# A change to a kernel

A Trainium2 kernel in Tile for eight cores. Each change is traced through the code before it is run; then its result is given, and at the end why.

## The inputs

From the reference program:

~~~python
kernel_name = 'mk_seq_postln_d1_jaxref_r4_6c9aba'
~~~

The reference program's inputs, by name, type and shape, before any split over the cores:

~~~text
L0_attn_x: bfloat16 [1, 4096, 256]
L0_attn_Wq: bfloat16 [256, 256]
L0_attn_bq: bfloat16 [256]
L0_attn_Wk: bfloat16 [256, 64]
L0_attn_bk: bfloat16 [64]
L0_attn_Wv: bfloat16 [256, 64]
L0_attn_bv: bfloat16 [64]
L0_attn_Wo: bfloat16 [256, 256]
L0_attn_bo: bfloat16 [256]
L0_ffn_W_r: bfloat16 [256, 256]
L0_ffn_W_k: bfloat16 [256, 256]
L0_ffn_W_v: bfloat16 [256, 256]
L0_ffn_mu_r: bfloat16 [256]
L0_ffn_mu_k: bfloat16 [256]
~~~

## The kernel

This version passes the check below.

~~~python
import itertools
from concourse import bass, mybir
from concourse.libnrt import PhysicalAddress, get_dma_mask_from_physical, logical_to_physical_core_id
from concourse.masks import make_identity
BF = mybir.dt.bfloat16
F32 = mybir.dt.float32
ACT = mybir.ActivationFunctionType
ALU = mybir.AluOpType
ENG = mybir.EngineType
NEG = -(2.0**100)
WARM = [21, 3]
ORDER = """
bias Q2 bias K0 Q2 Q1 K0 K1 Q1 K0 V2 K0 Q3 K0 K0 Q3 S02 K1 S00 V2 S02 K1 V2 V1 K1 V3 K1 X1 V0 S00 V1
S01 V3 X3 V0 K1 Q4 S01 V0 S12 Q4 X0 Q0 mu S12 S10 Q0 X4 mu mu A1 X2 wk0 S10 wk0 wk1 SH wk1 A1 SH S11
wr0 wr0 S31 wr1 S11 wr1 A0 A1 A0 S22 A1 A1 A2 S22 A0 Y1 A0 S31 Y1 A0 Y1 Y0 Y1 A2 S32 Y1 Y0 A2 Y1 S32
S20 Y1 Y1 A2 A2 Y0 S20 Y1 S21 Y0 Y2 Y0 Y1 S21 S30 Y1 Y0 Y0 Y0 S30 A3 Y0 Y2 Y0 A3 Y2 Y0 k1 Y2 A3 Y2
k1 A4 Y2 A3 Y2 k1 Y2 A3 r1 A4 Y2 Y3 A4 r1 Y3 Y2 Y3 A4 Y2 A4 Y3 Y4 r2 Y4 Y3 Y4 r2 Y3 k2 Y3 Y4 Y3 v1
Y4 k2 Y3 Y4 k2 Y3 Y4 v1 v2 Y4 Y3 v2 r3 Y4 v2 v1 k3 r3 v1 Y4 v2 k3 Y4 v1 k3 r4 v1 v2 v1 v2 k4 r4 v2
v1 v3 send1 k4 v2 k4 send2 v3 v4 v3 v4 v4 v3 v3 v4 v3 v4 v3 v4 v4 v3 send3 v4 send4
"""
def input_shard_spec():
    return {}
def kernel(tc, ins, outs):
    nc = tc.nc
    x = ins["L0_attn_x"]
    out = outs[0]
    groups = [list(range(8))]
    with (
        tc.sbuf_pool(name="const", bufs=1) as cp,
        tc.sbuf_pool(name="work", bufs=2) as wp,
        tc.psum_pool(name="ps_s", bufs=2) as ps_s,
        tc.psum_pool(name="ps_o", bufs=1) as ps_o,
        tc.psum_pool(name="ps_a", bufs=3) as ps_a,
        tc.manual_schedule(engines={ENG.PE, ENG.Activation, ENG.DVE, ENG.Pool}),
    ):
        braw = cp.tile([1, 320], BF, name="braw")
        brow = cp.tile([128, 384], BF, name="brow")
        x_sb = cp.tile([128, 5, 256], BF, name="x_sb")
        wq = cp.tile([128, 2, 256], BF, name="wq")
        wk = cp.tile([128, 2, 64], BF, name="wk")
        wv = cp.tile([128, 2, 64], BF, name="wv")
        wo = cp.tile([128, 2, 256], BF, name="wo")
        wrT = cp.tile([128, 2, 256], BF, name="wrT")
        wkT = cp.tile([128, 2, 256], BF, name="wkT")
        wvT = cp.tile([128, 2, 256], BF, name="wvT")
        bv = cp.tile([128, 64], BF, name="bv")
        bo = cp.tile([128, 256], BF, name="bo")
        xb = cp.tile([128, 5, 256], F32, name="xb")
        cols = cp.tile([128, 3], F32, name="cols")
        vm = cp.tile([16, 128], BF, name="vm")
        junk = cp.tile([128, 128], BF, name="junk")
        dummy = cp.tile([128, 1], F32, name="dummy")
        ident = cp.tile([128, 128], BF, name="ident")
        row0 = cp.tile([128, 128], BF, name="row0")
        nhalf = cp.tile([128, 1], F32, name="nhalf")
        gm = cp.tile([128, 4], F32, name="gm")
        mm = cp.tile([128, 64], BF, name="mm")
        mx = cp.tile([128, 64], BF, name="mx")
        lm = cp.tile([128, 2, 128], BF, name="lm")
        lx = cp.tile([128, 2, 128], BF, name="lx")
        tbl = cp.tile([128, 2, 8], F32, name="tbl")
        core = cp.tile([128, 2], F32, name="core")
        wk2 = cp.tile([128, 2, 4, 2, 16], BF, name="wk2")
        wq2 = cp.tile([128, 2, 2, 4, 32], BF, name="wq2")
        xT = cp.tile([128, 2, 640], BF, name="xT")
        kr = cp.tile([128, 640], BF, name="kr")
        k4 = cp.tile([128, 4, 640], BF, name="k4")
        qT = cp.tile([128, 2, 514], BF, name="qT")
        vv = cp.tile([128, 9, 4, 32], BF, name="vv")
        vx = cp.tile([128, 4, 2, 4, 32], BF, name="vx")
        starts = [0, 128, 256, 384, 512, 64, 192, 320, 448]
        muc = cp.tile([128, 8], F32, name="muc")
        rl = cp.tile([128, 5, 16], F32, name="rl")
        o_sb = cp.tile([128, 5, 256], BF, name="o_sb")
        zT = cp.tile([128, 2, 514], BF, name="zT")
        z_sb = cp.tile([128, 5, 256], BF, name="z_sb")
        mine = cp.tile([128, 4, 256], BF, name="mine")
        every = cp.tile([128, 7, 4, 256], BF, name="every")
        outv = out[0].rearrange("(r t p) f -> t p r f", r=8, t=4)
        def kxn(ap):
            return ap.rearrange("(o p) n -> p o n", p=128)
        def xrows(start, n):
            return x[0, bass.ds(start, n), :].rearrange("(t p) c -> p t c", p=128)
        pid = nc.sync.partition_id()
        nc.scalar.dma_start(wk[:], kxn(ins["L0_attn_Wk"][:, :]))
        nc.scalar.dma_start(wq[:], kxn(ins["L0_attn_Wq"][:, :]))
        nc.sync.dma_start_transpose(xT[:, :, 0:128], x[0, bass.ds((pid * 512 + 3968) % 4096, 128), :])
        nc.sync.dma_start_transpose(xT[:, :, 128:384], x[0, bass.ds(pid * 512, 256), :])
        nc.sync.dma_start_transpose(xT[:, :, 384:640], x[0, bass.ds(pid * 512 + 256, 256), :])
        nc.scalar.dma_start(wv[:], kxn(ins["L0_attn_Wv"][:, :]))
        nc.scalar.dma_start(bv[:], ins["L0_attn_bv"][:].partition_broadcast(128))
        nc.sync.dma_start(x_sb[:, 1:5, :], xrows(pid * 512, 512))
        nc.sync.dma_start(x_sb[0:1, 0, :], x[0, bass.ds((pid * 512 + 4095) % 4096, 1), :])
        for e in range(2):
            for jj in range(2):
                nc.sync.dma_start(wo[64 * jj : 64 * jj + 64, e, :],
                                  ins["L0_attn_Wo"].rearrange("(g j e d) n -> j e g d n", g=4, j=2, e=2)[jj, e])
        nc.sync.dma_start_transpose(wkT[:], ins["L0_ffn_W_k"][:, :])
        nc.sync.dma_start_transpose(wrT[:], ins["L0_ffn_W_r"][:, :])
        nc.sync.dma_start_transpose(wvT[:], ins["L0_ffn_W_v"][:, :])
        nc.gpsimd.dma_start(braw[:, 0:256], ins["L0_attn_bq"][:].unsqueeze(0))
        nc.gpsimd.dma_start(braw[:, 256:320], ins["L0_attn_bk"][:].unsqueeze(0))
        nc.vector.memset(junk[:], 0.0)
        nc.scalar.activation(dummy[:], junk[:, 0:1], ACT.Exp)
        nc.vector.memset(ident[:], 0.0)
        nc.vector.memset(mm[:], 0.0)
        nc.gpsimd.affine_select(out=ident[:], in_=ident[:], compare_op=ALU.not_equal, fill=1.0,
                                base=0, pattern=[[-1, 128]], channel_multiplier=1)
        for hf in range(2):
            rows = slice(64 * hf, 64 * hf + 64)
            nc.gpsimd.affine_select(out=mm[rows, :], in_=mm[rows, :], compare_op=ALU.is_ge, fill=NEG,
                                    base=0, pattern=[[1, 64]], channel_multiplier=-1)
        nc.vector.memset(brow[:], 0.0)
        nc.vector.memset(row0[:], 0.0)
        nc.vector.memset(row0[0:1, :], 1.0)
        nc.vector.memset(lm[:], 0.0)
        nc.vector.memset(tbl[:], 0.0)
        nc.vector.memset(tbl[:, 0, 0:1], 1.0)
        nc.vector.memset(tbl[:, 1, 1:8], 1.0)
        nc.vector.memset(nhalf[:], -0.5)
        nc.vector.memset(vv[:, :, :, 16:32], 1.0)
        nc.vector.memset(vm[:], 0.0)
        nc.vector.memset(vx[0:64, :, 1], 0.0)
        nc.vector.memset(vx[64:128, :, 0], 0.0)
        for e in range(2):
            nc.vector.tensor_copy(wk2[:, :, :, e, :], wk[:].rearrange("p o (g d) -> p o g d", g=4))
        for o in range(2):
            nc.vector.tensor_copy(wq2[:, o].rearrange("p j g r -> p g j r"),
                                  wq[:, o, :].rearrange("p (g j r) -> p g j r", g=4, j=2))
        nc.vector.tensor_copy(brow[0:1, 256:384].rearrange("a (g e d) -> a g e d", g=4, e=2),
                              braw[:, 256:320].rearrange("a (g d) -> a g d", g=4).unsqueeze(2).to_broadcast([1, 4, 2, 16]))
        nc.vector.tensor_copy(brow[0:1, 0:256].rearrange("a (j g r) -> a g j r", j=2, g=4),
                              braw[:, 0:256].rearrange("a (g j r) -> a g j r", g=4, j=2))
        ppid = nc.gpsimd.partition_id()
        nc.gpsimd.tensor_copy(core[:], tbl[:, :, bass.ds(ppid, 1)].rearrange("p a b -> p (a b)"))
        nc.gpsimd.dma_start(bo[:], ins["L0_attn_bo"][:].partition_broadcast(128))
        nc.gpsimd.dma_start(vm[0:2, :], ins["L0_ffn_mu_r"][:].rearrange("(o p) -> o p", p=128))
        nc.gpsimd.dma_start(vm[2:4, :], ins["L0_ffn_mu_k"][:].rearrange("(o p) -> o p", p=128))
        def part(shape, dtype=F32):
            return ps_a.tile([128] + shape, dtype, name="part", tag="a")
        def masks():
            for hf in range(2):
                rows = slice(64 * hf, 64 * hf + 64)
                idr = ident[rows, 64 * hf : 64 * hf + 64]
                nc.vector.tensor_copy(lm[rows, :, 64:128], idr.unsqueeze(1).to_broadcast([64, 2, 64]))
                nc.vector.tensor_copy(lx[rows].rearrange("p a (b c) -> p (a b) c", b=2),
                                      idr.unsqueeze(1).to_broadcast([64, 4, 64]))
            nc.vector.tensor_reduce(gm[:], ident[:].rearrange("p (h i d) -> p i h d", h=2, i=4), axis=mybir.AxisListType.XY,
                                    op=ALU.add)
            nc.vector.tensor_scalar(mx[:], mm[:], -1.0, NEG, op0=ALU.mult, op1=ALU.add)
            for hf in range(2):
                nc.vector.memset(lm[64 * hf : 64 * hf + 1, :, 64:128], 0.0)
                nc.vector.memset(mm[64 * hf : 64 * hf + 1, :], NEG)
            for hf in range(2):
                row = slice(64 * hf, 64 * hf + 1)
                nc.gpsimd.tensor_copy(lm[row, 1, 0:64], core[row, 0:1].to_broadcast([1, 64]))
                nc.gpsimd.tensor_copy(lx[row, 1, :].rearrange("p (b c) -> p b c", b=2)[:, :, 1:64],
                                      core[row, 0:1].unsqueeze(1).to_broadcast([1, 2, 63]))
        probs = {}
        keep = {}
        def copy(eng, dst, src):
            if eng == "v":
                nc.vector.tensor_copy(dst, src)
            else:
                nc.scalar.copy(dst, src)
        def warm():
            ps = ps_o.tile([128, 2, 256], F32, name="warm_ps", tag="o")
            for n in WARM:
                for _ in range(n):
                    nc.tensor.matmul(ps[:, 0, :], lhsT=junk[:], rhs=junk[:, 0:1].to_broadcast([128, 256]), start=True,
                                     stop=True)
                yield
        def bias_columns():
            pc = part([3])
            for i in range(3):
                nc.tensor.matmul(pc[:, i : i + 1], lhsT=brow[:, 128 * i : 128 * i + 128], rhs=row0[:, 0:1],
                                 start=(i == 0), stop=(i == 2), skip_group_check=True)
            yield
            nc.vector.tensor_copy(cols[:], pc[:])
        def mu_columns():
            pc = part([16], BF)
            nc.tensor.transpose(pc[:], vm[:], ident[0:16, 0:16])
            yield
            nc.vector.tensor_copy(muc[:, 0:4], pc[:, 0:4])
            yield
            nc.vector.tensor_scalar(muc[:, 4:8], muc[:, 0:4], -1.0, 1.0, op0=ALU.mult, op1=ALU.add)
        def kproj(t0, t1, eng):
            c0, c1 = 128 * t0, 128 * t1
            pk = part([c1 - c0])
            for o in range(2):
                nc.tensor.matmul(pk[:], lhsT=wk2[:, o].rearrange("p g e d -> p (g e d)"), rhs=xT[:, o, c0:c1],
                                 start=(o == 0), stop=(o == 1))
            yield
            copy(eng, kr[:, c0:c1], pk[:])
            for i in range(4):
                yield
                nc.vector.tensor_scalar(k4[:, i, c0:c1], kr[:, c0:c1], cols[:, 2:3], gm[:, i : i + 1], op0=ALU.add,
                                        op1=ALU.mult)
        def qproj(t, eng):
            n = 1 if t == 0 else 128
            q0 = 127 if t == 0 else 128 * t
            d0 = 512 if t == 0 else q0 - 128
            pq = part([2, 128])
            for jj in range(2):
                for o in range(2):
                    nc.tensor.matmul(pq[:, jj, 0:n], lhsT=wq2[:, o, jj].rearrange("p g r -> p (g r)"),
                                     rhs=xT[:, o, q0 : q0 + n], start=(jj == 0 and o == 0), stop=(jj == 1 and o == 1),
                                     skip_group_check=True)
            yield
            for jj in range(2):
                if eng == "v":
                    nc.vector.tensor_scalar(qT[:, jj, d0 : d0 + n], pq[:, jj, 0:n], cols[:, jj : jj + 1], None, op0=ALU.add)
                else:
                    nc.scalar.activation(qT[:, jj, d0 : d0 + n], pq[:, jj, 0:n], ACT.Identity, bias=cols[:, jj : jj + 1])
        def vproj(w0, w1):
            pv = part([4, 64])
            for w in range(w0, w1):
                for o in range(2):
                    nc.tensor.matmul(pv[:, w - w0, :], lhsT=xT[:, o, starts[w] : starts[w] + 128], rhs=wv[:, o, :],
                                     start=(w == w0 and o == 0), stop=(w == w1 - 1 and o == 1), skip_group_check=True)
            yield
            n = w1 - w0
            nc.vector.tensor_tensor(vv[:, w0:w1, :, 0:16], pv[:, 0:n, :].rearrange("p w (g d) -> p w g d", g=4),
                                    bv[:].rearrange("p (g d) -> p g d", g=4).unsqueeze(1).to_broadcast([128, n, 4, 16]),
                                    op=ALU.add)
            e1 = min(w1, 4)
            if w0 < e1:
                yield
                for par in range(2):
                    q = slice(64 * par, 64 * par + 64)
                    nc.gpsimd.tensor_copy(vx[q, w0:e1, par], vv[q, w0:e1])
        def scores(p, kind):
            s = ps_s.tile([128, 1024], F32, name="s", tag="s")
            if kind == 2:
                l, m = lx[:, 1 if p == 0 else 0, :], mx
            else:
                l, m = lm[:, 1 if p + kind == 0 else 0, :], mm
            for hf in range(2):
                rows = slice(64 * hf, 64 * hf + 64)
                for par in range(2) if kind == 2 else (None,):
                    c = slice(0, 128) if par is None else slice(64 * par, 64 * par + 64)
                    nc.tensor.matmul(s[c, 512 * hf : 512 * hf + 512], lhsT=l[rows, c],
                                     rhs=m[rows, :].unsqueeze(1).to_broadcast([64, 8, 64]),
                                     start=True, stop=False, skip_group_check=True)
            for i in range(4):
                for hf in range(2):
                    rows = slice(64 * hf, 64 * hf + 64)
                    c = 512 * hf + 128 * i
                    for par in range(2) if kind == 2 else (kind,):
                        b = 2 * p + par
                        if kind == 2:
                            dst, k0, n = s[64 * par : 64 * par + 64, c : c + 128], 64 * b, 64
                        else:
                            dst, k0, n = s[:, c : c + 128], 64 + 64 * b, 128
                        nc.tensor.matmul(dst, lhsT=k4[rows, i, k0 : k0 + n], rhs=qT[rows, :, 64 * b : 64 * b + 64],
                                         start=False, stop=(i == 3), skip_group_check=True)
            yield
            pr = wp.tile([128, 1024], BF, name=f"p{kind}", tag=f"p{kind}")
            nc.scalar.activation(pr[:], s[:], ACT.Exp, scale=0.25)
            probs[p, kind] = pr
        def scores_halo():
            s = ps_s.tile([128, 2, 512], F32, name="s", tag="s")
            for i in range(4):
                for hf in range(2):
                    rows = slice(64 * hf, 64 * hf + 64)
                    nc.tensor.matmul(s[:, hf, 2 * i : 2 * i + 2], lhsT=k4[rows, i, 0:128], rhs=qT[rows, :, 512:513],
                                     start=(i == 0), stop=(i == 3), skip_group_check=True)
            yield
            ph = cp.tile([128, 2, 8], BF, name="ph")
            nc.scalar.activation(ph[:], s[:, :, 0:8], ACT.Exp, scale=0.25)
            probs["halo"] = ph
        def rows_of(t):
            return 1 if t == 0 else 128
        def attend(t, eng):
            n = rows_of(t)
            po = ps_o.tile([128, 2, 256], F32, name="po", tag="o")
            if t == 0:
                for g in range(4):
                    c = 4 * (g % 2)
                    nc.tensor.matmul(po[32 * g : 32 * g + 32, 0, 0:4], lhsT=vv[:, 0, g, :],
                                     rhs=probs["halo"][:, g // 2, c : c + 4], start=True, stop=True, skip_group_check=True)
            else:
                p = t - 1
                for par in range(2):
                    win = (5 + p) if par == 0 else p + 1
                    for lhs, pr in ((vv[:, win], probs[p, par]), (vx[:, p, par], probs[p, 2])):
                        for g in range(4):
                            nc.tensor.matmul(po[32 * g : 32 * g + 32, par, :], lhsT=lhs[:, g, :],
                                             rhs=pr[:, 256 * g : 256 * g + 256], start=(par == 0 and lhs is not None and pr is probs[p, 0]),
                                             stop=(par == 1 and pr is probs[p, 2]), skip_group_check=True)
            yield
            a, m = (1, 1) if t == 0 else (2, 64)
            oT = wp.tile([128, 4, 2, 64], BF, name="oT", tag="oT")
            copy(eng, oT[:, :, 0:a, 0:m].rearrange("p f a q -> p a f q"),
                 po[:, 0:a, 0 : 4 * m].rearrange("p a (f q) -> p a f q", f=4))
            yield
            pt = part([16, 32], BF)
            for f in range(4):
                nc.tensor.transpose(pt[0:n, 4 * f : 4 * f + 4, :].rearrange("p g d -> p (g d)"),
                                    oT[:, f].rearrange("p a q -> p (a q)")[:, 0:n], ident[:])
            yield
            nc.vector.reciprocal(rl[0:n, t, :], pt[0:n, :, 16])
            yield
            nc.vector.tensor_tensor(o_sb[0:n, t, :].rearrange("p (h d) -> p h d", h=16), pt[0:n, :, 0:16],
                                    rl[0:n, t, :].unsqueeze(2).to_broadcast([n, 16, 16]), op=ALU.mult)
        def layernorm(dst, src, n, tag):
            st = cp.tile([128, 6], F32, name=f"st{tag}")
            mv = cp.tile([128, 2], F32, name=f"mv{tag}")
            ve = cp.tile([128, 2], F32, name=f"ve{tag}")
            nc.vector.bn_stats(st[0:n, :], src)
            yield
            nc.vector.bn_aggr(mv[0:n, :], st[0:n, :])
            yield
            nc.vector.tensor_scalar(ve[0:n, 1:2], mv[0:n, 1:2], 1e-5, None, op0=ALU.add)
            yield
            nc.gpsimd.tensor_tensor(ve[0:n, 0:1], ve[0:n, 1:2], nhalf[0:n, :], op=ALU.pow)
            yield
            nc.vector.tensor_scalar(dst, src, mv[0:n, 0:1], ve[0:n, 0:1], op0=ALU.subtract, op1=ALU.mult)
        def residual(t):
            n = rows_of(t)
            nc.gpsimd.tensor_tensor(xb[0:n, t, :], x_sb[0:n, t, :], bo[0:n, :], op=ALU.add)
            yield
        def project(t, eng):
            n = rows_of(t)
            pt = part([2, 128], BF)
            for o in range(2):
                nc.tensor.transpose(pt[:, o, 0:n], o_sb[0:n, t, 128 * o : 128 * o + 128], ident[0:n, 0:n])
            yield
            oT = cp.tile([128, 2, 128], BF, name=f"oTn{t}")
            copy(eng, oT[:, :, 0:n], pt[:, :, 0:n])
            yield
            y = part([256])
            for o in range(2):
                nc.tensor.matmul(y[0:n, :], lhsT=oT[:, o, 0:n], rhs=wo[:, o, :], start=(o == 0), stop=(o == 1))
            yield
            ys = cp.tile([128, 256], F32, name=f"ys{t}")
            nc.vector.tensor_tensor(ys[0:n, :], y[0:n, :], xb[0:n, t, :], op=ALU.add)
            yield
            yield from layernorm(z_sb[0:n, t, :], ys[0:n, :], n, f"z{t}")
            yield
            pz = part([2, 128], BF)
            for o in range(2):
                nc.tensor.transpose(pz[:, o, 0:n], z_sb[0:n, t, 128 * o : 128 * o + 128], ident[0:n, 0:n])
            yield
            if t == 0:
                nc.vector.tensor_scalar(zT[:, :, 0:1], pz[:, :, 0:1], core[:, 1:2], None, op0=ALU.mult)
            else:
                copy(eng, zT[:, :, 128 * t - 127 : 128 * t + 1], pz[:])
        wT = {}
        def ffn_scale(name, s):
            ws = cp.tile([128, 2, 256], BF, name=f"w{name}T{s}")
            wT[name, s] = ws
            for co in range(2):
                c = 4 * s + (0 if name == "r" else 2) + co
                nc.vector.tensor_scalar(ws[:, co, :], (wrT if name == "r" else wkT)[:, co, :], muc[:, c : c + 1], None,
                                        op0=ALU.mult)
                yield
        def zs(t, s, o):
            c = 128 * t - 127 - s
            return zT[:, o, c : c + 128]
        def ffn_k(t):
            pk = part([2, 128])
            for m in range(2):
                for s in range(2):
                    for o in range(2):
                        nc.tensor.matmul(pk[:, m, :], lhsT=wT["k", s][:, o, 128 * m : 128 * m + 128], rhs=zs(t, s, o),
                                         start=(m == 0 and s == 0 and o == 0), stop=(m == 1 and s == 1 and o == 1),
                                         skip_group_check=True)
            yield
            kl = cp.tile([128, 2, 128], BF, name=f"kl{t}")
            nc.scalar.activation(kl[:], pk[:], ACT.Relu, scale=0.5**0.5)
            yield
            ka = cp.tile([128, 2, 128], BF, name=f"ka{t}")
            nc.vector.tensor_tensor(ka[:], kl[:], kl[:], op=ALU.mult)
            keep["ka", t] = ka
        def ffn_r(t):
            pr = part([256])
            for s in range(2):
                for o in range(2):
                    nc.tensor.matmul(pr[:], lhsT=zs(t, s, o), rhs=wT["r", s][:, o, :],
                                     start=(s == 0 and o == 0), stop=(s == 1 and o == 1))
            yield
            th = cp.tile([128, 256], F32, name=f"th{t}")
            nc.scalar.activation(th[:], pr[:], ACT.Tanh, scale=0.5)
            keep["th", t] = th
        def ffn_v(t, eng):
            ka = keep["ka", t]
            pv = part([256])
            for m in range(2):
                nc.tensor.matmul(pv[:], lhsT=ka[:, m, :], rhs=wvT[:, m, :], start=(m == 0), stop=(m == 1))
            yield
            gt = cp.tile([128, 256], F32, name=f"gt{t}")
            nc.vector.scalar_tensor_tensor(gt[:], keep["th", t][:], 1.0, pv[:], op0=ALU.add, op1=ALU.mult)
            yield
            u = cp.tile([128, 256], F32, name=f"u{t}")
            (nc.gpsimd if eng == "p" else nc.vector).tensor_tensor(u[:], gt[:], z_sb[:, t, :], op=ALU.add)
            yield
            yield from layernorm(mine[:, t - 1, :], u[:], 128, f"o{t}")
        def send(cc, t):
            for arm in tc.SwitchCoreId([ENG.Pool, ENG.SP], n=256):
                rank = arm.logical % 8
                if rank:
                    dst = logical_to_physical_core_id(arm.logical - rank, arm.node_id_4, trn_type="TRN2")
                    pa = PhysicalAddress.from_phys(dst, node_id=arm.node_id_4)
                    cc.remote_dma(every[:, rank - 1, t, :], mine[:, t, :], remote_sem=cc.sems[t], pid=pa.pnc,
                                  routing_id=pa.rid, dma_engine_mask=get_dma_mask_from_physical(arm.pa.phys, dst))
                else:
                    if t == 0:
                        cc.wait_entry_barrier(synchronizes=[every[:]])
                    inc = 0
                    for r in range(1, 8):
                        src = logical_to_physical_core_id(arm.logical + r, arm.node_id_4, trn_type="TRN2")
                        inc += bin(get_dma_mask_from_physical(src, arm.pa.phys)).count("1")
                    cc.wait_inc(cc.sems[t], inc, acquire=[every[:, :, t, :]])
                    nc.sync.dma_start(outv[t][:, 0, :], mine[:, t, :])
                    nc.sync.dma_start(outv[t][:, 1:8, :], every[:, :, t, :])
        todo = {
            "warm": warm(),
            "bias": bias_columns(),
            "mu": mu_columns(),
            "K0": kproj(0, 3, 's'),
            "K1": kproj(3, 5, 'v'),
            "V0": vproj(0, 2),
            "V1": vproj(5, 7),
            "V2": vproj(2, 5),
            "V3": vproj(7, 9),
            "SH": scores_halo(),
        }
        for p in range(4):
            for kind in range(3):
                todo[f"S{p}{kind}"] = scores(p, kind)
        for t in range(5):
            todo[f"Q{t}"] = qproj(t, "vsvvv"[t])
            todo[f"A{t}"] = attend(t, "svsss"[t])
            todo[f"X{t}"] = residual(t)
            todo[f"Y{t}"] = project(t, "svsvv"[t])
        for t in range(1, 5):
            todo[f"k{t}"] = ffn_k(t)
            todo[f"r{t}"] = ffn_r(t)
            todo[f"v{t}"] = ffn_v(t, " vppp"[t])
        for name in "kr":
            for half in range(2):
                todo[f"w{name}{half}"] = ffn_scale(name, half)
        def run(names):
            for name in names:
                next(todo[name], None)
        order = ORDER.split()
        cut = order.index("send1")
        run(["warm"])
        masks()
        run(order[:cut])
        with tc.collective(replica_groups=groups, shared_outs=[every[:]], sems=4) as cc:
            for name in order[cut:]:
                if name.startswith("send"):
                    send(cc, int(name[4:]) - 1)
                else:
                    run([name])
~~~

## The check

Each version is built for the chip and then run in the instruction-level simulator with its race detector on. The run must end, and the outputs must be finite and agree with the reference within bounds. A version can fail by a data race, a semaphore race, a deadlock, NaN or inf, wrong values, a read of memory that it has not written, or a refusal by the build. The simulator fills memory that was never written with NaN and refuses most reads of bytes that still belong to an earlier tile. Tile gives a tile its slot at its first write; tiles of one tag take their slots in the order in which the code first writes them, while other ready work may be reordered; a deadlock over slots is found when the kernel is built.

## Change 1, to the kernel above

~~~diff
--- before.py
+++ after.py
@@ -9,14 +9,15 @@
 ENG = mybir.EngineType
 NEG = -(2.0**100)
 WARM = [21, 3]
+SENDS = [(0, 2), (2, 2)]
 ORDER = """
 bias Q2 bias K0 Q2 Q1 K0 K1 Q1 K0 V2 K0 Q3 K0 K0 Q3 S02 K1 S00 V2 S02 K1 V2 V1 K1 V3 K1 X1 V0 S00 V1
 S01 V3 X3 V0 K1 Q4 S01 V0 S12 Q4 X0 Q0 mu S12 S10 Q0 X4 mu mu A1 X2 wk0 S10 wk0 wk1 SH wk1 A1 SH S11
 wr0 wr0 S31 wr1 S11 wr1 A0 A1 A0 S22 A1 A1 A2 S22 A0 Y1 A0 S31 Y1 A0 Y1 Y0 Y1 A2 S32 Y1 Y0 A2 Y1 S32
 S20 Y1 Y1 A2 A2 Y0 S20 Y1 S21 Y0 Y2 Y0 Y1 S21 S30 Y1 Y0 Y0 Y0 S30 A3 Y0 Y2 Y0 A3 Y2 Y0 k1 Y2 A3 Y2
-k1 A4 Y2 A3 Y2 k1 Y2 A3 r1 A4 Y2 Y3 A4 r1 Y3 Y2 Y3 A4 Y2 A4 Y3 Y4 r2 Y4 Y3 Y4 r2 Y3 k2 Y3 Y4 Y3 v1
-Y4 k2 Y3 Y4 k2 Y3 Y4 v1 v2 Y4 Y3 v2 r3 Y4 v2 v1 k3 r3 v1 Y4 v2 k3 Y4 v1 k3 r4 v1 v2 v1 v2 k4 r4 v2
-v1 v3 send1 k4 v2 k4 send2 v3 v4 v3 v4 v4 v3 v3 v4 v3 v4 v3 v4 v4 v3 send3 v4 send4
+k1 A4 Y2 A3 Y2 k1 Y2 A3 r1 A4 Y2 Y3 A4 r1 Y3 Y2 Y3 A4 Y2 A4 F F Y3 Y4 r2 Y4 Y3 F F Y4 r2 Y3 k2 Y3 Y4
+Y3 v1 Y4 k2 Y3 Y4 k2 Y3 Y4 v1 v2 Y4 Y3 v2 r3 Y4 v2 v1 k3 r3 v1 Y4 v2 k3 Y4 v1 k3 r4 v1 v2 v1 v2 k4
+r4 v2 v1 v3 k4 v2 k4 v3 v4 v3 v4 guard send0 v4 v3 v3 v4 v3 v4 v3 v4 v4 v3 v4 send1
 """
 def input_shard_spec():
     return {}
@@ -71,12 +72,14 @@
         starts = [0, 128, 256, 384, 512, 64, 192, 320, 448]
         muc = cp.tile([128, 8], F32, name="muc")
         rl = cp.tile([128, 5, 16], F32, name="rl")
+        ones = cp.tile([128, 1], BF, name="ones")
+        unsafe = cp.tile([1, 1], mybir.dt.int32, name="unsafe")
         o_sb = cp.tile([128, 5, 256], BF, name="o_sb")
         zT = cp.tile([128, 2, 514], BF, name="zT")
         z_sb = cp.tile([128, 5, 256], BF, name="z_sb")
         mine = cp.tile([128, 4, 256], BF, name="mine")
         every = cp.tile([128, 7, 4, 256], BF, name="every")
-        outv = out[0].rearrange("(r t p) f -> t p r f", r=8, t=4)
+        outv = out[0].rearrange("(r t p) f -> p r t f", r=8, t=4)
         def kxn(ap):
             return ap.rearrange("(o p) n -> p o n", p=128)
         def xrows(start, n):
@@ -119,6 +122,8 @@
         nc.vector.memset(tbl[:, 1, 1:8], 1.0)
         nc.vector.memset(nhalf[:], -0.5)
         nc.vector.memset(vv[:, :, :, 16:32], 1.0)
+        nc.gpsimd.memset(rl[:, 0, :], 1.0)
+        nc.gpsimd.memset(ones[:], 1.0)
         nc.vector.memset(vm[:], 0.0)
         nc.vector.memset(vx[0:64, :, 1], 0.0)
         nc.vector.memset(vx[64:128, :, 0], 0.0)
@@ -158,6 +163,11 @@
                                       core[row, 0:1].unsqueeze(1).to_broadcast([1, 2, 63]))
         probs = {}
         keep = {}
+        tiles = {}
+        def own(name, shape, dtype):
+            if name not in tiles:
+                tiles[name] = cp.tile(shape, dtype, name=name)
+            return tiles[name]
         def copy(eng, dst, src):
             if eng == "v":
                 nc.vector.tensor_copy(dst, src)
@@ -303,10 +313,83 @@
             yield
             nc.vector.tensor_tensor(o_sb[0:n, t, :].rearrange("p (h d) -> p h d", h=16), pt[0:n, :, 0:16],
                                     rl[0:n, t, :].unsqueeze(2).to_broadcast([n, 16, 16]), op=ALU.mult)
+        def check_sums():
+            clip = own("clip", [128, 80], F32)
+            good = own("good", [128, 80], BF)
+            rows = rl[:].rearrange("p t h -> p (t h)")
+            nc.gpsimd.tensor_scalar(clip[:], rows, 1e-30, 1e30, op0=ALU.max, op1=ALU.min)
+            nc.gpsimd.tensor_tensor(good[:], clip[:], rows, op=ALU.is_equal)
+            yield
+            pc = part([80])
+            nc.tensor.matmul(pc[0:1, :], lhsT=ones[:, 0:1], rhs=good[:], start=True, stop=True)
+            yield
+            least = own("least", [1, 1], F32)
+            nc.vector.tensor_reduce(least[:], pc[0:1, :], axis=mybir.AxisListType.X, op=ALU.min)
+            yield
+            nc.vector.tensor_scalar(unsafe[:], least[:], 127.5, None, op0=ALU.is_lt)
+        def attend_with_max(t):
+            n = rows_of(t)
+            w = 128 if t == 0 else 256
+            d0 = 512 if t == 0 else 128 * t - 128
+            k0 = 0 if t < 2 else 128 * t - 128
+            keys = [0] if t == 0 else [t - 1, t]
+            far = own("far", [128, 2, 256], F32)
+            if t == 1:
+                nc.vector.memset(far[:], 0.0)
+                for k in range(2):
+                    nc.gpsimd.affine_select(out=far[:, k, :], in_=far[:, k, :], compare_op=ALU.is_ge, fill=NEG, base=-1,
+                                            pattern=[[1, 256]], channel_multiplier=-1)
+                    nc.gpsimd.affine_select(out=far[:, k, :], in_=far[:, k, :], compare_op=ALU.is_ge, fill=NEG, base=128,
+                                            pattern=[[-1, 256]], channel_multiplier=1)
+                first = own("first", [128, 1], F32)
+                nc.vector.tensor_scalar(first[:], core[:, 0:1], NEG, None, op0=ALU.mult)
+                nc.vector.tensor_tensor(far[:, 1, 0:128], far[:, 1, 0:128], first[:].to_broadcast([128, 128]), op=ALU.add)
+            for i in range(4):
+                s = ps_s.tile([128, 4, 256], F32, name="s", tag="s")
+                for jj in range(2):
+                    for hf in range(2):
+                        rows = slice(64 * hf, 64 * hf + 64)
+                        nc.tensor.matmul(s[0:n, 2 * hf + jj, 0:w], lhsT=qT[rows, jj, d0 : d0 + n],
+                                         rhs=k4[rows, i, k0 : k0 + w], start=(jj == 0), stop=(jj == 1),
+                                         skip_group_check=True)
+                sc = own("sc", [128, 4, 256], F32)
+                if t == 0:
+                    nc.vector.tensor_scalar(sc[0:n, :, 0:w], s[0:n, :, 0:w], 0.25, None, op0=ALU.mult)
+                else:
+                    nc.vector.scalar_tensor_tensor(sc[:], s[:], 0.25, far[:, 1 if t == 1 else 0, :].unsqueeze(1).to_broadcast([128, 4, 256]),
+                                                   op0=ALU.mult, op1=ALU.add)
+                top = own("top", [128, 4], F32)
+                nc.vector.tensor_reduce(top[0:n, :], sc[0:n, :, 0:w], axis=mybir.AxisListType.X, op=ALU.max)
+                nc.vector.tensor_tensor(sc[0:n, :, 0:w], sc[0:n, :, 0:w], top[0:n, :].unsqueeze(2).to_broadcast([n, 4, w]),
+                                        op=ALU.subtract)
+                pb = own("pb", [128, 4, 256], BF)
+                nc.scalar.activation(pb[0:n, :, 0:w], sc[0:n, :, 0:w], ACT.Exp)
+                total = own("total", [128, 4], F32)
+                nc.vector.tensor_reduce(total[0:n, :], pb[0:n, :, 0:w], axis=mybir.AxisListType.X, op=ALU.add)
+                nc.vector.reciprocal(total[0:n, :], total[0:n, :])
+                pt = part([8, 128], BF)
+                for h in range(4):
+                    for k in range(len(keys)):
+                        nc.tensor.transpose(pt[:, 2 * h + k, 0:n], pb[0:n, h, 128 * k : 128 * k + 128], ident[0:n, 0:n])
+                pT = own("pT", [128, 4, 2, 128], BF)
+                nc.vector.tensor_copy(pT[:, :, 0 : len(keys), 0:n],
+                                      pt[:].rearrange("p (h k) q -> p h k q", k=2)[:, :, 0 : len(keys), 0:n])
+                po = part([4, 16])
+                for h in range(4):
+                    g = (4 * (h // 2) + i) // 2
+                    for k, win in enumerate(keys):
+                        nc.tensor.matmul(po[0:n, h, :], lhsT=pT[:, h, k, 0:n], rhs=vv[:, win, g, 0:16],
+                                         start=(h == 0 and k == 0), stop=(h == 3 and k == len(keys) - 1), skip_group_check=True)
+                for h in range(4):
+                    hf, jj = h // 2, h % 2
+                    v = 4 * hf + i
+                    c = 16 * (((v % 2) * 2 + jj) * 4 + v // 2)
+                    nc.vector.tensor_tensor(o_sb[0:n, t, c : c + 16], po[0:n, h, :], total[0:n, h : h + 1].to_broadcast([n, 16]),
+                                            op=ALU.mult)
         def layernorm(dst, src, n, tag):
-            st = cp.tile([128, 6], F32, name=f"st{tag}")
-            mv = cp.tile([128, 2], F32, name=f"mv{tag}")
-            ve = cp.tile([128, 2], F32, name=f"ve{tag}")
+            st = own(f"st{tag}", [128, 6], F32)
+            mv = own(f"mv{tag}", [128, 2], F32)
+            ve = own(f"ve{tag}", [128, 2], F32)
             nc.vector.bn_stats(st[0:n, :], src)
             yield
             nc.vector.bn_aggr(mv[0:n, :], st[0:n, :])
@@ -326,14 +409,14 @@
             for o in range(2):
                 nc.tensor.transpose(pt[:, o, 0:n], o_sb[0:n, t, 128 * o : 128 * o + 128], ident[0:n, 0:n])
             yield
-            oT = cp.tile([128, 2, 128], BF, name=f"oTn{t}")
+            oT = own(f"oTn{t}", [128, 2, 128], BF)
             copy(eng, oT[:, :, 0:n], pt[:, :, 0:n])
             yield
             y = part([256])
             for o in range(2):
                 nc.tensor.matmul(y[0:n, :], lhsT=oT[:, o, 0:n], rhs=wo[:, o, :], start=(o == 0), stop=(o == 1))
             yield
-            ys = cp.tile([128, 256], F32, name=f"ys{t}")
+            ys = own(f"ys{t}", [128, 256], F32)
             nc.vector.tensor_tensor(ys[0:n, :], y[0:n, :], xb[0:n, t, :], op=ALU.add)
             yield
             yield from layernorm(z_sb[0:n, t, :], ys[0:n, :], n, f"z{t}")
@@ -348,7 +431,7 @@
                 copy(eng, zT[:, :, 128 * t - 127 : 128 * t + 1], pz[:])
         wT = {}
         def ffn_scale(name, s):
-            ws = cp.tile([128, 2, 256], BF, name=f"w{name}T{s}")
+            ws = own(f"w{name}T{s}", [128, 2, 256], BF)
             wT[name, s] = ws
             for co in range(2):
                 c = 4 * s + (0 if name == "r" else 2) + co
@@ -367,10 +450,10 @@
                                          start=(m == 0 and s == 0 and o == 0), stop=(m == 1 and s == 1 and o == 1),
                                          skip_group_check=True)
             yield
-            kl = cp.tile([128, 2, 128], BF, name=f"kl{t}")
+            kl = own(f"kl{t}", [128, 2, 128], BF)
             nc.scalar.activation(kl[:], pk[:], ACT.Relu, scale=0.5**0.5)
             yield
-            ka = cp.tile([128, 2, 128], BF, name=f"ka{t}")
+            ka = own(f"ka{t}", [128, 2, 128], BF)
             nc.vector.tensor_tensor(ka[:], kl[:], kl[:], op=ALU.mult)
             keep["ka", t] = ka
         def ffn_r(t):
@@ -380,7 +463,7 @@
                     nc.tensor.matmul(pr[:], lhsT=zs(t, s, o), rhs=wT["r", s][:, o, :],
                                      start=(s == 0 and o == 0), stop=(s == 1 and o == 1))
             yield
-            th = cp.tile([128, 256], F32, name=f"th{t}")
+            th = own(f"th{t}", [128, 256], F32)
             nc.scalar.activation(th[:], pr[:], ACT.Tanh, scale=0.5)
             keep["th", t] = th
         def ffn_v(t, eng):
@@ -389,31 +472,32 @@
             for m in range(2):
                 nc.tensor.matmul(pv[:], lhsT=ka[:, m, :], rhs=wvT[:, m, :], start=(m == 0), stop=(m == 1))
             yield
-            gt = cp.tile([128, 256], F32, name=f"gt{t}")
+            gt = own(f"gt{t}", [128, 256], F32)
             nc.vector.scalar_tensor_tensor(gt[:], keep["th", t][:], 1.0, pv[:], op0=ALU.add, op1=ALU.mult)
             yield
-            u = cp.tile([128, 256], F32, name=f"u{t}")
+            u = own(f"u{t}", [128, 256], F32)
             (nc.gpsimd if eng == "p" else nc.vector).tensor_tensor(u[:], gt[:], z_sb[:, t, :], op=ALU.add)
             yield
             yield from layernorm(mine[:, t - 1, :], u[:], 128, f"o{t}")
-        def send(cc, t):
+        def send(cc, n):
+            t, m = SENDS[n]
             for arm in tc.SwitchCoreId([ENG.Pool, ENG.SP], n=256):
                 rank = arm.logical % 8
                 if rank:
                     dst = logical_to_physical_core_id(arm.logical - rank, arm.node_id_4, trn_type="TRN2")
                     pa = PhysicalAddress.from_phys(dst, node_id=arm.node_id_4)
-                    cc.remote_dma(every[:, rank - 1, t, :], mine[:, t, :], remote_sem=cc.sems[t], pid=pa.pnc,
+                    cc.remote_dma(every[:, rank - 1, t : t + m, :], mine[:, t : t + m, :], remote_sem=cc.sems[n], pid=pa.pnc,
                                   routing_id=pa.rid, dma_engine_mask=get_dma_mask_from_physical(arm.pa.phys, dst))
                 else:
-                    if t == 0:
+                    if n == 0:
                         cc.wait_entry_barrier(synchronizes=[every[:]])
                     inc = 0
                     for r in range(1, 8):
                         src = logical_to_physical_core_id(arm.logical + r, arm.node_id_4, trn_type="TRN2")
                         inc += bin(get_dma_mask_from_physical(src, arm.pa.phys)).count("1")
-                    cc.wait_inc(cc.sems[t], inc, acquire=[every[:, :, t, :]])
-                    nc.sync.dma_start(outv[t][:, 0, :], mine[:, t, :])
-                    nc.sync.dma_start(outv[t][:, 1:8, :], every[:, :, t, :])
+                    cc.wait_inc(cc.sems[n], inc, acquire=[every[:, :, t : t + m, :]])
+                    nc.sync.dma_start(outv[:, 0, t : t + m, :], mine[:, t : t + m, :])
+                    nc.sync.dma_start(outv[:, 1:8, t : t + m, :], every[:, :, t : t + m, :])
         todo = {
             "warm": warm(),
             "bias": bias_columns(),
@@ -425,6 +509,7 @@
             "V2": vproj(2, 5),
             "V3": vproj(7, 9),
             "SH": scores_halo(),
+            "F": check_sums(),
         }
         for p in range(4):
             for kind in range(3):
@@ -445,13 +530,24 @@
             for name in names:
                 next(todo[name], None)
         order = ORDER.split()
-        cut = order.index("send1")
+        cut = order.index("guard")
+        first = order.index("send0")
         run(["warm"])
         masks()
         run(order[:cut])
-        with tc.collective(replica_groups=groups, shared_outs=[every[:]], sems=4) as cc:
-            for name in order[cut:]:
+        with tc.If(nc.values_load(unsafe[0:1, 0:1], min_val=0, max_val=1) != 0):
+            for t in range(5):
+                attend_with_max(t)
+                for _ in project(t, "v"):
+                    pass
+            for t in range(1, 5):
+                for step in (ffn_k(t), ffn_r(t), ffn_v(t, "v")):
+                    for _ in step:
+                        pass
+        run(order[cut + 1 : first])
+        with tc.collective(replica_groups=groups, shared_outs=[every[:]], sems=len(SENDS)) as cc:
+            for name in order[first:]:
                 if name.startswith("send"):
-                    send(cc, int(name[4:]) - 1)
+                    send(cc, int(name[4:]))
                 else:
                     run([name])
~~~

### Trace

1. The hunks, in order.
 - `SENDS = [(0, 2), (2, 2)]`; `ORDER` gains four `F`, a `guard`, and `send0`/`send1` in place of four sends.
 - New SBUF tiles `ones` and `unsafe`; `outv` becomes `p r t f`.
 - Pool memsets of `rl[:, 0, :]` and `ones`.
 - `own` caches tiles of `cp` by name.
 - `check_sums` uses one tag-`a` bank; `attend_with_max` uses tags `s` and `a` and tiles `far`, `first`, `sc`, `top`, `pb`, `total`, `pT`.
 - `layernorm`, `project`, `ffn_*` take their tiles from `own`.
 - `send` moves two row blocks per semaphore; `sems=len(SENDS)` is 2.
 - A `tc.If` on `unsafe` reruns attention and everything after it.

2. Are all bytes that `check_sums` reads written? It reads all of `rl`, [128, 5, 16]. For t = 1..4, `nc.vector.reciprocal(rl[0:n, t, :], ...)` writes 128 rows; for t = 0 only row 0. The new `nc.gpsimd.memset(rl[:, 0, :], 1.0)` fills rows 0..127 of block 0 early. Row 0 is then overwritten by A0's reciprocal, and Tile orders that write-after-write. Every byte has a writer.

3. Are those writers traced before `F`? `attend` has five steps, with the reciprocal in the fourth. The A3 entries number three on the line starting `S20` and two on the next, so five. A4 occurs five times before `F F`; the fifth stands directly before it. A0, A1 and A2 finish on earlier lines. The dependency of `F` on `rl` is therefore recorded.

4. Does the test give the right bit? With sums in range, `clip` equals `rl` exactly, so `good` is 1.0. The `ones` matmul gives 128 in each of 80 columns, `least` is 128, and `128 < 127.5` is 0. `unsafe` becomes int32 0. A zero or infinite reciprocal fails the equality and gives 127 or fewer. The matmul writes fp32 to PSUM, VectorE reads that PSUM row, and Pool touches only SBUF. This agrees with the PSUM access table of the Trainium skill. The reduction writes fp32, so no low-precision sum appears.

5. Can the extra tag-`a` tile deadlock the three slots? `project` has eleven steps: pt, copy, y, ys, five of layernorm, pz, copy. Just before `F F` the allocations are Y3 pt, A4 pt, Y2 pz, Y3 y.
 - The readers Y3#2, A4#5 and Y2#11 are all traced before the second `F`, so only Y3's y is live when `pc` is first written.
 - Next come Y3#4 (releases y), Y4#1 (pt) and r2#1 (pr). Live tiles are pc, Y4 pt and r2 pr: exactly three.
 - Then Y4#2 releases pt and the third `F` releases pc, before Y4#3 writes its y.
 Each release precedes the claim that needs it in code order, and the engines keep that order under `manual_schedule`. No cycle forms.

6. Are generators in flight across `guard` consistent? `ffn_v` has eight steps. Before `guard`, v1 and v2 have eight each, v3 has three (through `u`), and v4 has two (through `gt`). Afterwards v4 occurs six times and v3 five times, which completes both. No tag-`a` tile lives across the branch, since v4's `gt` step already read `pv`.

7. What if a tile's first write lies inside an untaken branch? `u4`, `sto3`, `mvo3`, `veo3` and their t = 4 counterparts are first traced inside the `If`. After it, v4#3 writes all of `u4` before v4#4 reads it. v3#4 writes `sto3` before the aggregation, and `ve` column 1 is written before the power reads it. Thus an untaken branch leaves no unwritten read. `far`, `sc`, `pb` and `pT` are not used after it.

8. If the branch is taken, does `own` keep state coherent? `gt4`, `z_sb` and `u3` are rewritten under the same names, and the suspended v3 and v4 steps read these same tiles. `keep["ka", t]` refers to the cached tile. No stale copy arises.

9. Is the branch body legal for the build, even when untaken? `s` as [128, 4, 256] fp32 takes 4 KiB, the old size. `pt` of [8, 128] bf16 takes exactly 2 KiB, one bank. PSUM stays at 4 + 1 + 3 banks. For `s[0:n, 2 * hf + jj, 0:w]`, hf = 0 and hf = 1 fall in different banks, so the two row tiles do not share one.
 In each bank, jj = 0 starts and clears the bits; jj = 1 writes other columns with clear bits and overwrites. The Trainium skill's page on PSUM states exactly this. `po` likewise starts once and then uses disjoint columns per head.
 Each VectorE instruction here has at most one PSUM input: `s` with `far`, `po` with `total`.

10. Do its indices stay in range? t = 0: keys 0..127, query 512. t = 1: k0 = 0, w = 256, queries 0..127. t = 4: keys 384..639 and queries 384..511. Windows `t - 1, t` reach 4, with starts 0..512. `far` is first written at t = 1 and first read there; the t = 0 trip only names it. Space for `far`, `sc`, `pb` and `pT` is 2 + 4 + 2 + 2 KiB, small growth in a pool well below its limit.

11. Does every engine see `unsafe` before branching? `nc.values_load(unsafe[0:1, 0:1], ...)` reads the tile written by the fourth `F`, far earlier in the trace. That is a tracked read of a written int32. How the load is lowered is not printed, so it remains a small build risk.

12. Do the sends still count correctly? For n = 0, t, m = 0, 2; for n = 1, t, m = 2, 2. Each sender makes one remote DMA per semaphore, and rank 0 sums the mask bits of seven senders. The count depends on DMAs and masks, not on bytes, so the same `inc` fits. Each send has its own semaphore. The entry barrier still comes at n = 0, before the first wait. `send0` reads `mine[:, 0:2]`, finished by v1#8 and v2#8; `send1` follows v3#8 and v4#8.

13. Is the output address right? `out` row is r·512 + t·128 + p. `outv[:, 1:8, t:t+2, :]` is [128, 7, 2, 256], matching `every[:, :, t:t+2, :]`; the own block is [128, 2, 256] on both sides. The partition is dim 0 on the SBUF side and the last dim is contiguous. The DRAM side keeps four dims, because r steps 131072 elements and t steps 32768. The DMA page of the Trainium skill gives no rule against four dims for such a copy. All 4096 rows are covered: two halves for each of eight ranks.

14. Weighing. No certain fault was found. The riskiest new accesses are the reads through `tc.If`, closed by the full rewrites of `u4` and the layernorm tiles after it, and the extra `pc` slot, closed by the third `F` preceding Y4#3. The residual risk is a builder refusal around the load, the branch or the four-dim store. The forecast is a pass.

Verdict before the run: it passes the check (chance of passing: 77 in 100).

### Result

The version was refused by the build.

~~~text
AssertionError: tensor_tensor on nc.gpsimd: is_equal with in0 dt.float32, in1 dt.float32 and out dt.bfloat16 has no Pool-engine datapath: with a floating-point out the Pool engine runs only pow, or add, subtract and mult on floating-point inputs (neuron-cc: NCC_IBIR766 "the Pool engine only supports pow/add/subtract/mult for float TensorTensor", or NCC_IXCG966 / NCC_IXCG083 when in0 is a 32- or 64-bit integer); use nc.vector.tensor_tensor
~~~

## Trying a fix

The message refuses `tensor_tensor on nc.gpsimd` for `is_equal` with both inputs fp32 and a bf16 output: with a floating-point output, Pool runs only `pow`, or add, subtract and mult on floating-point inputs. The change added `nc.gpsimd.tensor_tensor(good[:], clip[:], rows, op=ALU.is_equal)` in `check_sums`. There `clip` is F32, `rows` is a view of the F32 `rl`, and `good` is BF. The comparison has to run on an engine that has it; the message names `nc.vector.tensor_tensor`. All three operands are in SBUF and start at partition 0, so only the engine needs changing. The clipping line before it is a `tensor_scalar`, and was traced without a refusal. The other printed Pool `tensor_tensor` lines use `pow` or `add` on floats, so they need no change.

~~~diff
--- before.py
+++ after.py
@@ -319,5 +319,5 @@
             rows = rl[:].rearrange("p t h -> p (t h)")
             nc.gpsimd.tensor_scalar(clip[:], rows, 1e-30, 1e30, op0=ALU.max, op1=ALU.min)
-            nc.gpsimd.tensor_tensor(good[:], clip[:], rows, op=ALU.is_equal)
+            nc.vector.tensor_tensor(good[:], clip[:], rows, op=ALU.is_equal)
             yield
             pc = part([80])
~~~

VectorE takes the comparison and writes the same 0 or 1 in bf16. It waits for Pool's `clip`, which itself waits only for reciprocals already earlier in VectorE's order, so no cycle forms. Tile sizes and PSUM slots stay the same. The build stopped before `values_load`, the `If` and the four-dim stores, so a second fault may be hidden there; that risk outweighs any from the edit. A pass remains likelier than not. Chance of passing: 73 in 100.

The patched version was refused by the build.

~~~text
ValueError: Unable to balance aps with more than 3 dims for APs out and every_154 with shapes [128, 7, 2, 256] and [128, 7, 2, 256]; aps [[256, 128], [131072, 7], [32768, 2], [1, 256]] and [[7168, 128], [1024, 7], [256, 2], [1, 256]]
Generated at kernel.py:500
ant_traceback:   File "test.py", line 546, in test_kernel
_ret = kernel(tc, ins, outs)
File "kernel.py", line 551, in kernel
send(cc, int(name[4:]))
File "kernel.py", line 500, in send
nc.sync.dma_start(outv[:, 1:8, t : t + m, :], every[:, :, t : t + m, :])
I-1819:  SP DMACopy wait:S[Pool_sequencer_88]>=2 wait:S[DMAHW1_88]>=32 wait:S[collective_0_88]>=80 out=[sym_ap(out)] in=[sym_ap(every_154)] queue=qSPDynamicHW mode=Copy oob_is_err=True cce_op=AluOpType.bypass single_packet=False ant_dge_precooked=False  update:S[DMAHW1_88]+=16 layer=timed_kernel
~~~

### A second try, on top of the first

The first try's cause was right: its fault is gone, and the build now reaches a fault it hid, in `send`. The message says the patterns of `out` and `every_154`, both [128, 7, 2, 256], cannot be balanced with more than 3 dims. The change put two row blocks in one store, `outv[:, 1:8, t : t + m, :]` from `every[:, :, t : t + m, :]`. In `out`, rank steps 131072 and block 32768, so 7 blocks of 2 rows by 32768 give 65536, not 131072; in `every`, 1024 differs from 2 times 256. Neither side's 7 and 2 merge. The last dim cannot merge in `out`, as 32768 is not 256. A repair needs one such dim fewer per store: one per row block. The sends and waits can keep two blocks, and the own store is [128, 2, 256], three dims.

~~~diff
--- before.py
+++ after.py
@@ -498,5 +498,6 @@
                     cc.wait_inc(cc.sems[n], inc, acquire=[every[:, :, t : t + m, :]])
                     nc.sync.dma_start(outv[:, 0, t : t + m, :], mine[:, t : t + m, :])
-                    nc.sync.dma_start(outv[:, 1:8, t : t + m, :], every[:, :, t : t + m, :])
+                    for b in range(t, t + m):
+                        nc.sync.dma_start(outv[:, 1:8, b, :], every[:, :, b, :])
         todo = {
             "warm": warm(),
~~~

Each store is now [128, 7, 256] on both sides, with steps 131072 and 1024 in the middle: three dims, the shape the passing kernel stored. Blocks 0 to 3 are each written once, and both stores read bytes acquired by the same wait. Counts and semaphores stay unchanged. Tracing reached `send` past the `If`, so those lines were accepted there; what remains is the rest of the build and the simulator. A pass is likely. Chance of passing: 82 in 100.

The patched version passed the check.

The patched version passes: `nc.vector` and one store per row block cure the refusals. Not shown are a chip run, or whether the `If` arm ran. The two-block gathered store is given up; two-block sends stay. Corrections: `clip` does not wait "only for reciprocals", but also follows Pool's memset of `rl[:, 0, :]`. And "7 blocks of 2 rows by 32768 give 65536" should read 2 blocks.

## Why change 1 failed

The first refusal's rule comes from the message: a Pool `tensor_tensor` with a floating-point output has no comparison. The instruction itself is refused, so the values in `rl` and the later branch play no part. The kernel before the change had no Pool comparison of two tensors.

The second rule, again from a message: a DMA whose two access patterns need more than three dims, once both are cut to a common shape, cannot be built. Here it refused an `nc.sync.dma_start` inside the arm of rank 0. Before the change each gathered store took one row block, `outv[t][:, 1:8, :]` from `every[:, :, t, :]`, so partition, rank and column were its only dims. Taking `t : t + m` added the block as a fourth.

On a chip. The build refuses this version, so no program exists and nothing reaches a chip.

The trace in hindsight. Step 4 went wrong. It took `good` as the equality of `clip` and `rl`, then closed legality with "Pool touches only SBUF". That checks the memory Pool may reach, not whether Pool runs `is_equal` on float tensors. The code marked the place: the passing kernel's Pool `tensor_tensor` calls use `ALU.add` (in `residual` and `ffn_v`) and `ALU.pow` (in `layernorm`).

Step 13 worked out the four dims and the steps 131072 and 32768 correctly, then took a store of that shape as allowed. The earlier store, with three dims, gave no support for a fourth. Step 14 did list the four-dim store among the possible refusals, beside the load and the branch, which the patched version builds unchanged, but it left out the Pool comparison. Step 9 asked about build legality for the branch body, while both refused lines lie outside it.

To carry over. When a change adds a Pool `tensor_tensor`, check the operation together with its input and output dtypes against what Pool runs, not only whether its operands lie in SBUF; a comparison of two tensors with a floating-point output is refused there. When it widens a DMA slice, count the dims that remain after merging on both sides: more than three are refused.
